# A change to a kernel

A Trainium2 kernel in raw Bass. Each change is traced through the code before it is run; then its result is given, and at the end why.

## The inputs

From the reference program:

~~~python
kernel_name = 'mk_flamingo_gated_d1_seqx_r2_d42bd2'
~~~

The reference program's inputs, by name, type and shape:

~~~text
x: float32 [8, 224, 512]
ctx_1024: float32 [8, 750, 512]
g_xattn: float32 [1]
g_ffn: float32 [1]
L0_xattn_Wq: float32 [512, 512]
L0_xattn_Wkv: float32 [512, 1024]
L0_xattn_Wout: float32 [512, 512]
L0_xattn_gm: float32 [512]
L0_xattn_bm: float32 [512]
L0_xattn_gl: float32 [512]
L0_xattn_bl: float32 [512]
L0_ffn_W_fc: float32 [2048, 512]
L0_ffn_W_proj: float32 [512, 2048]
~~~

## The kernel

This version passes the check below. Parts that the changes do not touch are left out, as marked.

~~~python
from contextlib import ExitStack
import concourse.bass as bass
from concourse import mybir
F32 = mybir.dt.float32
F32R = mybir.dt.float32r
BF16 = mybir.dt.bfloat16
ALU = mybir.AluOpType
ACT = mybir.ActivationFunctionType
AX = mybir.AxisListType
P = 128
EPS = 1e-5
LOWEST = -3.0e38
# ... lines 13 to 15 left out
def flamingo_block(nc, x, ctx_in, g_xattn, g_ffn, Wq, Wkv, Wout, gm, bm, gl, bl, WfcT, WprojT, out):
    B, L, D = x.shape
    T = ctx_in.shape[1]
    F = WfcT.shape[1]
    DH = 64
    HEADS = D // DH
    DC = D // P
    LT = L // 2
    CTX_TILES = 6
    CT = T // CTX_TILES
    TILES = CTX_TILES + 2
    KEYS = T + L
    HALF = (KEYS // 2 + 1) // 2 * 2
    XO = 2
# ... lines 30 to 35 left out
    ROWS = [CT] * CTX_TILES + [LT] * 2
# ... lines 37 to 48 left out
    assert CT * CTX_TILES == T and CT <= P and HALF <= 512 and D == 512
# ... lines 50 to 53 left out
    FINAL = GROUPS - 1
# ... lines 55 to 61 left out
    with keep:
        def sb(stack, name, shape, dt=F32):
            return stack.enter_context(nc.sbuf_tensor(name, shape, dt))
        def sem(name):
            return keep.enter_context(nc.semaphore(name))
# ... lines 67 to 85 left out
        score = keep.enter_context(nc.psum_tensor("score", [P, 4, 512], F32))
        work = [keep.enter_context(nc.psum_tensor(f"work{i}", [P, 512], F32)) for i in range(2)]
        maxes = keep.enter_context(nc.psum_tensor("maxes", [P, 512], F32))
        heads_out = keep.enter_context(nc.psum_tensor("heads_out", [P, 512], F32))
# ... lines 90 to 92 left out
        wq = sb(a, "wq", [P, 2, DC, D], F32R)
        wk = sb(a, "wk", [P, 2, DC, D], F32R)
        wv = sb(a, "wv", [P, 2, DC, D], F32R)
        xT = sb(a, "xT", [P, 2, DC, KEYS + 2 * XO], F32R)
# ... lines 97 to 99 left out
        sb(a, "spare2", [P, 4 * L - D - 16 * XO - P])
# ... lines 101 to 145 left out
        def z_bank(g, i):
            return score[:, i, :] if g == 0 else (work[0], work[1], maxes, heads_out)[i][:, :]
# ... lines 148 to 160 left out
        def kq_bank(c, u, first):
            return work[kq_index(c, u, first) % 2]
        def value_bank(t):
            return work[(t + t // VF) % 2]
        def tile_bank(t):
            return score[:, t % 4, :]
        def out_bank(b, i):
            return (heads_out, maxes)[i][:, :] if isinstance(b, int) else work[i][:, :]
        def up_bank(j):
            return work[j % 2]
# ... lines 171 to 186 left out
        w_hi = sem("w_hi")
        w_lo = [sem(f"w_lo{i}") for i in range(4)]
# ... lines 189 to 197 left out
        ends_hi = sem("ends_hi")
# ... lines 199 to 208 left out
        xhi_done = sem("xhi_done")
        xlo_done = sem("xlo_done")
        kq_mm = sem("kq_mm")
# ... lines 212 to 283 left out
        ENDS = (slice(0, XO), slice(XO + KEYS, KEYS + 2 * XO))
# ... lines 285 to 295 left out
        def _(sp):
# ... lines 297 to 329 left out
            sp.wait_ge(w_lo[0], DC)
            load_weight(2, Wkv[:, D:2 * D], staged[2])
            sp.wait_ge(w_lo[1], DC)
# ... lines 333 to 372 left out
            sp.wait_ge(kq_mm, NA * 12)
# ... lines 374 to 395 left out
        def _(pe):
            def product(bank, lhs, rhs, chunks, passes=PASSES):
                n = 0
                for i, j in passes:
                    for k in range(chunks):
                        mm = pe.matmul(bank, lhs(i, k), rhs(j, k), start=(n == 0),
                                       stop=(n == len(passes) * chunks - 1))
                        n += 1
                return mm
            def transposes(b, g, first=False):
                pe.wait_ge(ln_done, (b - 1) * TILES + 4 * (g + 1))
                for k in range(DC):
                    if g == 1:
                        pe.wait_ge(xlo_done, b * 2 * DC + (k + 1))
                    elif not first:
                        pe.wait_ge(top_done, b * PAIRS * FOLDS - FOLDS - (2 if k < 2 else 0))
                    for t in range(4 * g, 4 * g + 4):
                        at = AT[t] - GROUP_AT[g]
                        mm = pe.transpose(score[:, k, at:at + ROWS[t]], xin[0:ROWS[t], t, k * P:(k + 1) * P],
                                          ident[0:ROWS[t], 0:ROWS[t]])
                    mm.then_inc(tr_done, 1)
            def keys_queries(b, c, us=range(3), first=False):
                cols = slice(c * P, (c + 1) * P)
                for u in us:
                    if c == 0 and u < 2:
                        pe.wait_ge(xlo_done, b * 2 * DC + (4, 8)[u])
                    n = kq_index(c, u, first)
                    if n == 8:
                        pe.wait_ge(v_done, b * VF + 5)
                    elif n == 9:
                        pe.wait_ge(v_lat, b * VL + 1)
                    elif n == 10:
                        pe.wait_ge(v_lat, b * VL + 2)
                    elif n == 11:
                        pe.wait_ge(kq_done, b * 12 + 10)
                    elif n >= 2 or not first:
                        pe.wait_ge(kq_done, b * 12 + (n - 1))
                    bank = kq_bank(c, u, first)
                    ends = XO if with_shift(c, u, first) else 0
                    lo, hi = ((XO - ends, XO + HALF), (XO + HALF, XO + KEYS), (XO + T, XO + KEYS + ends))[u]
                    product(bank[:, 0:hi - lo], lambda i, k: (wk if u < 2 else wq)[:, i, k, cols],
                            lambda i, k: xT[:, i, k, lo:hi], DC).then_inc(kq_mm, 1)
            def values(b, t):
# ... lines 439 to 449 left out
                product(value_bank(t)[0:ROWS[t], :], lambda i, k: xT[:, i, k, XO + AT[t]:XO + AT[t] + ROWS[t]],
                        lambda i, k: wv[:, i, k, :], DC).then_inc(v_mm, 1)
            def scores(b, p, half, first=False, last=False):
# ... lines 453 to 455 left out
                for k in (2 * half, 2 * half + 1):
# ... lines 457 to 460 left out
                    elif p == 3:
                        pe.wait_ge(xlo_done, b * 2 * DC + (3 * DC + 2 * k + 2))
                    elif first:
                        pe.wait_ge(xlo_done, DC + 2 * k + 2)
                    else:
                        pe.wait_ge(top_done, n * FOLDS - (2 if k == 0 else 0))
                    for t in (2 * k, 2 * k + 1):
                        for n_, (i, j) in enumerate(PASSES):
                            for e in range(2):
                                rows = slice(e * DH, (e + 1) * DH)
                                mm = pe.matmul(score[0:ROWS[t], 2 * (k % 2) + e, t % 2 * L:(t % 2 + 1) * L],
                                               kst[rows, s, i, AT[t]:AT[t] + ROWS[t]], qst[rows, s, j, :],
                                               start=(n_ == 0), stop=(n_ == 2))
                    mm.then_inc(s_mm, 1)
# ... lines 475 to 480 left out
            def attend(b, p, bank=heads_out):
                pe.wait_ge(v_done, b * VF + VF)
                if bank is heads_out:
                    pe.wait_ge(on_done, b * PAIRS + p)
                pe.wait_ge(exp_done, b * HEADS + (2 * p + 2))
                for t in range(TILES):
                    if t >= VF:
                        pe.wait_ge(v_lat, b * VL + (t - VF + 1))
                    for e in range(2):
                        h = 2 * p + e
                        mm = pe.matmul(bank[e * DH:(e + 1) * DH, 0:L], vals[0:ROWS[t], t, h * DH:(h + 1) * DH],
                                       probs[0:ROWS[t], h % 4, t * L:(t + 1) * L],
                                       start=(t == 0), stop=(t == TILES - 1))
                mm.then_inc(pv_mm, 1)
            def totals(b, p, bank=heads_out):
                if bank is heads_out:
# ... lines 497 to 499 left out
                for e in range(2):
                    mm = pe.matmul(bank[e * DH:(e + 1) * DH, L:2 * L], ones[0:CT, :],
                                   dsum[0:CT, (2 * p + e) % 4, :], start=True, stop=True)
                mm.then_inc(pv_done, 1)
# ... lines 504 to 510 left out
            def group_transpose(g, i):
                pe.wait_ge(z_done, T0[g] + (i + 1))
                bank = z_bank(g, i)
                for k in range(DC):
                    mm = pe.transpose(bank[:, k * P:(k + 1) * P], zt[:, i, k * P:(k + 1) * P], ident[:, :])
                mm.then_inc(zt_mm, 1)
            def up(g, j, lo=0, hi=len(PASSES)):
# ... lines 518 to 527 left out
                for m in range(lo, hi):
                    w, a_ = PASSES[m]
                    for k in range(DC):
                        mm = pe.matmul(up_bank(j)[:, 0:n], wf[:, w, j, k * P:(k + 1) * P], zT[:, a_, k, 0:n],
                                       start=(m == 0 and k == 0), stop=(m == len(PASSES) - 1 and k == DC - 1))
                if hi == len(PASSES):
                    mm.then_inc(up_mm, 1)
            def down(g, j, ds=range(DC)):
# ... lines 536 to 540 left out
                for d in ds:
                    for m, (w, a_) in enumerate(PASSES):
                        mm = pe.matmul(score[:, d, 0:n], wp[:, w, j, d * P:(d + 1) * P], h_part(g, j, a_)[:, 0:n],
                                       start=(j == 0 and m == 0), stop=(j == FC - 1 and m == 2))
                    if j == FC - 1:
                        mm.then_inc(y_mm, 1)
                    elif d == DC - 1:
                        mm.then_inc(down_mm, 1)
            def batch(b):
# ... lines 550 to 552 left out
                keys_queries(b, 2, (2,))
# ... lines 554 to 559 left out
                keys_queries(b, 3, (0,))
                scores(b, 2, 1)
                keys_queries(b, 3, (1, 2))
# ... lines 563 to 566 left out
                keys_queries(b + 1, 0, (0,))
                max_rows(b, 2)
                scores(b, 3, 0)
                keys_queries(b + 1, 0, (1,))
                scores(b, 3, 1)
                totals(b, 1)
                keys_queries(b + 1, 0, (2,))
                keys_queries(b + 1, 1, (0,))
                attend(b, 2)
                keys_queries(b + 1, 1, (1,))
                max_transposes(b, 3)
                keys_queries(b + 1, 1, (2,))
# ... lines 579 to 581 left out
                keys_queries(b + 1, 2, (0, 1))
# ... lines 583 to 585 left out
                values(b + 1, 1)
                max_transposes(b + 1, 0)
                totals(b, 3)
                scores(b + 1, 1, 0)
                max_rows(b + 1, 0)
                values(b + 1, 2)
                values(b + 1, 3)
                scores(b + 1, 1, 1)
                out_projection(b, False)
            def last_batch(b):
                values(b, 4)
                max_transposes(b, 1)
                values(b, 5)
                max_rows(b, 1)
                keys_queries(b, 2, (2,))
                values(b, 6)
                values(b, 7)
                attend(b, 0)
                totals(b, 0)
                scores(b, 2, 0)
                keys_queries(b, 3, (0,))
                scores(b, 2, 1)
                keys_queries(b, 3, (1, 2))
                for i in range(4):
                    pe.wait_ge(top_done, (b * PAIRS + 2) * FOLDS + (4 if i < 2 else 6))
                    group_transpose(0, i)
                max_transposes(b, 2)
                attend(b, 1)
                max_rows(b, 2)
                totals(b, 1)
                scores(b, 3, 0, last=True)
                up(0, 0)
                scores(b, 3, 1)
                up(0, 1)
                up(0, 2, 0, 2)
                max_transposes(b, 3)
                up(0, 2, 2, 3)
                max_rows(b, 3)
                attend(b, 2)
                up(0, 3)
                up(0, 4)
                attend(b, 3, maxes)
                totals(b, 2)
                totals(b, 3, maxes)
                up(0, 5)
                pe.wait_ge(top_done, NA * PAIRS * FOLDS)
                down(0, 0)
                out_projection(b, True)
                for j in range(1, UPS - LAG):
                    down(0, j)
            def row_product(w, at, ready):
                product(heads_out[:, :], lambda i, k: offsets[:, i, k, at:at + P], lambda i, k: w[:, i, k, :], DC,
                        passes=((0, 0), (1, 0), (0, 1))).then_inc(ready, 1)
            def row_columns(ready, done):
                pe.wait_ge(ready, 1)
                for c in range(DC):
                    mm = pe.transpose(heads_out[:, c * P:(c + 1) * P], vrow[:, c * P:(c + 1) * P], ident[:, :])
                mm.then_inc(done, 1)
            def first_transposes(*ts):
                for t in ts:
                    g = t // 4
                    if t in LN_ACT:
                        pe.wait_ge(ln_act, LN_ACT.index(t) + 1)
                    else:
                        pe.wait_ge(ln_pool, LN_POOL.index(t) + 1)
                    at = AT[t] - GROUP_AT[g]
                    for k in range(DC):
                        if g == 1 and t == 4:
                            pe.wait_ge(xlo_done, k + 1)
                        mm = pe.transpose(score[:, k, at:at + ROWS[t]], xin[0:ROWS[t], t, k * P:(k + 1) * P],
                                          ident[0:ROWS[t], 0:ROWS[t]])
                        if t == 4 * g + 3:
                            mm.then_inc(tr_done, 1)
# ... lines 659 to 673 stand in the diff
            keys_queries(0, 0, (2,), first=True)
            keys_queries(0, 1, (1,), first=True)
            pe.wait_ge(kq_done, 4)
            scores(0, 0, 0, first=True)
            keys_queries(0, 1, (2,), first=True)
            keys_queries(0, 2, (0,), first=True)
            scores(0, 0, 1)
            keys_queries(0, 2, (1,), first=True)
            pe.wait_ge(w_lo[2], DC)
            pe.wait_ge(dshift_done, 2)
            row_product(wv, 0, v_row_mm)
            values(0, 0)
            row_columns(v_row, v_shift_mm)
            values(0, 1)
            pe.wait_ge(v_shift, 1)
            max_transposes(0, 0)
            scores(0, 1, 0)
            max_rows(0, 0)
            values(0, 2)
            values(0, 3)
            scores(0, 1, 1)
            pe.wait_ge(w_lo[3], DC)
            with pe.Fori(0, NA - 1) as b:
                batch(b)
            last_batch(NA - 1)
            def group_transposes(g):
                for i in range(NT[g]):
                    if i < 2:
                        pe.wait_ge(relu_done, g * FC - 1 + i)
                    elif g > 1:
                        pe.wait_ge(fin_done, T0[min(g - 1, SMALL - 1)])
                    group_transpose(g, i)
            def last_down(at, n, bank, back, after):
                if bank == 0:
                    pe.wait_ge(y_done, FINAL * DC + 1)
                d = DC - 1
                for j in range(FC):
                    for m, (w, a_) in enumerate(PASSES):
                        mm = pe.matmul(score[:, bank, 0:n], wp[:, w, j, d * P:(d + 1) * P],
                                       h_part(FINAL, j, a_)[:, at:at + n],
                                       start=(j == 0 and m == 0), stop=(j == FC - 1 and m == 2))
                    if j == FC - 1:
                        mm.then_inc(y_mm, 1)
                    if j == after:
                        unit_back(back)
            def spikes_back(g, *tiles):
                n = TOK[g]
                pe.wait_ge(spk_done, g * 2 + 2)
                if g == FINAL - 1:
                    pe.wait_ge(z_lo, T0[GROUPS])
                for i in tiles:
                    if T0[g] + i >= 2:
                        pe.wait_ge(fin_done, T0[g] + i - 1)
                    bank = spike_bank(T0[g] + i)
                    for k in range(DC):
                        mm = pe.transpose(bank[:, k * P:(k + 1) * P], spikes[:, k * n + i * P:k * n + (i + 1) * P],
                                          ident_b[:, :])
                    mm.then_inc(spkT_mm, 1)
            def unit_back(u):
                d, at, n, _ = UNITS[u]
                pe.wait_ge(spk_done, FINAL * 2 + (u + 1))
                pe.wait_ge(fin_done, T0[FINAL] + u - 1)
                last = spikes[:, d * TG + at:d * TG + at + n]
                bank = spike_bank(T0[FINAL] + u) if u == 0 else (maxes, heads_out)[(T0[FINAL] + u) % 2]
                if u > 0:
                    pe.wait_ge(step_spk, 4 * u)
                for i in range(n // P):
                    tile = slice(i * P, (i + 1) * P)
                    if u == 0:
                        mm = pe.transpose(bank[:, tile], last[:, tile], ident_b[:, :])
                    else:
                        for k in range(5):
                            mm = pe.matmul(bank[:, tile], step_spikes(u)[:, k, tile] if k < 4 else last[:, tile],
                                           ident_b[:, :], start=(k == 0), stop=(k == 4))
                mm.then_inc(spkT_mm, 1)
# ... lines 749 to 810 left out
        def _(act):
# ... lines 812 to 826 left out
            def kq_hi_parts(b, c, *us, first=False):
                s = c % 2
                if not first or c == 2:
                    act.wait_ge(s_mm, b * PAIRS * STEPS_S + (c - 1) * STEPS_S)
                for u in us:
                    act.wait_ge(kq_mm, b * 12 + (kq_index(c, u, first) + 1))
                    bank = kq_bank(c, u, first)
                    ends = XO if with_shift(c, u, first) else 0
                    if ends:
                        done = first_shift if first else late_shift
                        n = FIRST_SHIFTS.index((c, u)) + 1 if first else b * 3 + (LATE_SHIFTS.index((c, u)) + 1)
                        at = 0 if u == 0 else L
                        act.activation(shift[:, u // 2, c, :], bank[:, at:at + ends], ACT.Copy).then_inc(done, 1)
                        act.wait_ge(done, n)
                    if u == 0:
                        act.activation(kst[:, s, 0, 0:HALF], bank[:, ends:ends + HALF], ACT.Identity,
                                       bias=shift[:, 0, c, 0:1]).then_inc(kq_hi, 1)
                    elif u == 1:
                        act.activation(kst[:, s, 0, HALF:T], bank[:, 0:T - HALF], ACT.Identity,
                                       bias=shift[:, 0, c, 0:1])
                        act.activation(kst[:, s, 0, T:KEYS], bank[:, T - HALF:KEYS - HALF], ACT.Identity,
                                       bias=shift[:, 0, c, 1:2]).then_inc(kq_hi, 1)
                    else:
                        act.activation(qst[:, s, 0, :], bank[:, 0:L], ACT.Identity,
                                       bias=shift[:, 1, c, 1:2]).then_inc(kq_hi, 1)
# ... lines 852 to 871 left out
            def hi_chunks(b, g, *ks):
                for k in ks:
                    if g == 0 and k == 0:
                        act.wait_ge(kq_mm, b * 12)
                        act.wait_ge(v_mm, b * TILES)
                    act.wait_ge(tr_done, b * 2 * DC + (g * DC + k + 1))
                    if g == 0:
                        act.activation(xT[:, 0, k, XO:XO + 4 * CT], score[:, k, 0:4 * CT], ACT.Copy,
                                       scale=gain[:, 0, k:k + 1]).then_inc(xhi_done, 1)
                    else:
                        act.activation(xT[:, 0, k, XO + 4 * CT:XO + T], score[:, k, 0:2 * CT], ACT.Copy,
                                       scale=gain[:, 0, k:k + 1])
                        act.activation(xT[:, 0, k, XO + T:XO + KEYS], score[:, k, 2 * CT:2 * CT + L], ACT.Copy,
                                       scale=gain[:, 2, k:k + 1]).then_inc(xhi_done, 1)
# ... lines 886 to 928 left out
            def last_batch(b):
# ... lines 930 to 932 left out
                kq_hi_parts(b, 2, 2)
# ... lines 934 to 938 left out
                kq_hi_parts(b, 3, 0)
                copy_scores(b, 2, 2, 3)
                kq_hi_parts(b, 3, 1, 2)
# ... lines 942 to 967 left out
                heads_hi(b, 3)
                act.wait_ge(pv_done, NA * PAIRS)
                split_weights(7, 8, 9)
                squares(0, 3)
                relus(0, 5)
                split_weights(10, 11)
                squares(0, 4)
                split_weights(12, 13)
                squares(0, 5)
            def batch(b):
                copy_values(b, 3)
                exponentials(b, 1)
                copy_values(b, 4, 5)
                kq_hi_parts(b, 2, 2)
                variances(b + 1, 0)
                variances(b + 1, 1)
                layer_norm(b + 1, 0)
                exponentials(b, 2)
                copy_scores(b, 2, 0, 1)
                exponentials(b, 3)
                kq_hi_parts(b, 3, 0)
                heads_hi(b, 0)
                copy_scores(b, 2, 2, 3)
                layer_norm(b + 1, 1)
                kq_hi_parts(b, 3, 1)
                hi_chunks(b + 1, 0, 0)
                kq_hi_parts(b, 3, 2)
                hi_chunks(b + 1, 0, 1, 2, 3)
                hi_chunks(b + 1, 1, 0, 1, 2, 3)
                kq_hi_parts(b + 1, 0, 0)
                copy_scores(b, 3, 0, 1)
                exponentials(b, 4)
                kq_hi_parts(b + 1, 0, 1)
                copy_scores(b, 3, 2)
                exponentials(b, 5)
                copy_scores(b, 3, 3)
                kq_hi_parts(b + 1, 0, 2)
                heads_hi(b, 1)
                kq_hi_parts(b + 1, 1, 0, 1, 2)
                copy_scores(b + 1, 0, 0, 1)
                exponentials(b, 6)
                exponentials(b, 7)
                copy_scores(b + 1, 0, 2)
                kq_hi_parts(b + 1, 2, 0)
                heads_hi(b, 2)
                copy_scores(b + 1, 0, 3)
                kq_hi_parts(b + 1, 2, 1)
                copy_values(b + 1, 0, 1)
                copy_scores(b + 1, 1, 0, 1)
                heads_hi(b, 3)
                copy_values(b + 1, 2)
                exponentials(b + 1, 0)
                copy_scores(b + 1, 1, 2, 3)
            def split_hi(i, w, *ks):
                for k in ks:
                    if i == 0:
                        act.wait_ge(wk_in[k // 2], 16)
                    else:
                        act.wait_ge(w_in[i], 16)
                    act.activation(w[:, 0, k, :], staged[i][:, k, :], ACT.Copy,
                                   scale=QSCALE if i == 1 else 1.0).then_inc(w_hi, 1)
            def take_row(ready, done):
                act.wait_ge(ready, 1)
                act.activation(vrow[:, :], heads_out[:, :], ACT.Copy).then_inc(done, 1)
            def first_norm(t):
                r = ROWS[t]
                act.wait_ge(first_rstd, t // 2 + 1)
                act.activation(xin[0:r, t, :], xin[0:r, t, :], ACT.Identity, bias=nmr[0:r, t:t + 1],
                               scale=rstd[0:r, t:t + 1]).then_inc(ln_act, 1)
            act.dma_start(xin[EVEN:CT, 0:4, :], first_tiles(0, 4)[EVEN:CT]).then_inc(ends_in[0], 16)
            for i, v in enumerate((gm, bm, gl, bl)):
                act.dma_start(vectors[i * DC:(i + 1) * DC, :],
                              v.rearrange("(k p) -> k p", p=P)).then_inc(vec_in, 16)
# ... lines 1041 to 1046 stand in the diff
            act.wait_ge(gain_ready, 1)
            for end in ENDS:
# ... lines 1049 to 1064 stand in the diff
                           .to_broadcast([P, DC, LT]), ACT.Copy).then_inc(shift_hi, 1)
            kq_hi_parts(0, 0, 1, 2, first=True)
            split_hi(2, wv, 0, 1, 2, 3)
            kq_hi_parts(0, 1, 1, first=True)
            act.wait_ge(pad_ready, 2)
            copy_scores(0, 0, 0, 1, first=True)
            kq_hi_parts(0, 1, 2, first=True)
            copy_scores(0, 0, 2, 3, first=True)
            kq_hi_parts(0, 2, 0, first=True)
            split_hi(3, wo, 0, 1, 2, 3)
            kq_hi_parts(0, 2, 1, first=True)
            take_row(v_row_mm, v_row)
            act.wait_ge(small_in, 32)
            act.activation(gate[:, :], gate_in[:, :], ACT.Tanh).then_inc(gate_half, 1)
            act.wait_ge(w_lo[2], DC)
            act.wait_ge(w_lo[3], DC)
            copy_values(0, 0)
            act.wait_ge(v_shift_mm, 1)
            act.activation(shift[:, 2, :, 0:1], heads_out[:, :].rearrange("p (c r) -> p c r", c=DC)[:, :, LT:LT + 1],
                           ACT.Copy).then_inc(v_shift, 1)
            copy_values(0, 1)
            copy_scores(0, 1, 0, 1, first=True)
            copy_values(0, 2)
            exponentials(0, 0)
            copy_scores(0, 1, 2, 3, first=True)
            act.wait_ge(v_shift, 1)
            with act.Fori(0, NA - 1) as b:
                batch(b)
            last_batch(NA - 1)
            def take_y(g):
                n = TOK[g]
                if g != SMALL:
                    act.wait_ge(spk_done, g * 2)
                act.wait_ge(*lo_ready(len(PIECES) - 1))
                for d in range(DC):
                    act.wait_ge(y_mm, g * DC + (d + 1))
                    act.activation(y_at(g)[:, d * n:(d + 1) * n], score[:, d, 0:n], ACT.Copy).then_inc(y_done, 1)
            def group(g):
                for j in range(UPS if g == 0 else 0, FC):
                    relus(g, j)
                    if g == 0:
                        split_weights(*with_neurons(j)[:1])
                    squares(g, j)
                    if g == 0:
                        split_weights(*with_neurons(j)[1:])
                    if j == MOMENTS[g] + 1:
                        group_variances(g + 1)
                    if j == MOMENTS[g] + 3:
                        group_norm(g + 1)
                group_hi(g + 1, *range(NT[g + 1]))
                take_y(g)
            def final_group():
                for j in range(FC):
                    relus(FINAL, j)
                    squares(FINAL, j)
                act.wait_ge(spk_done, FINAL * 2)
                for u, (d, at, n, bank) in enumerate(UNITS):
                    y = neuron[:, d * TG + at:d * TG + at + n]
                    act.wait_ge(y_mm, FINAL * DC + (u + 1))
                    act.activation(y, score[:, bank, 0:n], ACT.Copy).then_inc(y_done, 1)
                    if u == 0:
                        continue
                    if u > 2:
                        act.wait_ge(spkT_mm, T0[FINAL] + u - 1)
                    for k in range(4):
                        if k == 0:
                            act.wait_ge(y_done, FINAL * DC + (u + 1))
                        else:
                            act.wait_ge(lif, FINAL * LIF_OPS + 12 + 8 * (u - 1) + 2 * k)
                        act.wait_ge(step_spk, max(4 * (u - 1) + k - 1, 0))
                        act.activation(relu[:, k % 2, 0:n], y if k == 0 else mem_at(u, k - 1), ACT.Relu,
                                       bias=eps[:, 2:3], scale=1.0 if k == 0 else -1.0).then_inc(over, 1)
                        act.wait_ge(over, 4 * (u - 1) + k + 1)
                        act.activation(step_spikes(u)[:, k, :], relu[:, k % 2, 0:n], ACT.Sign).then_inc(step_spk, 1)
            for g in range(FINAL):
                group(g)
            final_group()
        @block.vector
        def _(dve):
# ... lines 1144 to 1181 left out
            def kq_lo_parts(b, c, *us, first=False):
                s = c % 2
                for u in us:
                    bank = kq_bank(c, u, first)
                    dve.wait_ge(kq_hi, b * 12 + (kq_index(c, u, first) + 1))
                    if u < 2:
                        parts = ((0, HALF, 0),) if u == 0 else ((HALF, T, 0), (T, KEYS, 1))
                        at = parts[0][0] - (XO if u == 0 and with_shift(c, u, first) else 0)
                        for lo, hi, v in parts:
                            ins = dve.scalar_tensor_tensor(kst[:, s, 1, lo:hi], bank[:, lo - at:hi - at],
                                                           shift[:, 0, c, v:v + 1], kst[:, s, 0, lo:hi].bitcast(F32),
                                                           ALU.add, ALU.subtract)
                        ins.then_inc(kq_done, 1)
                    else:
                        dve.scalar_tensor_tensor(qst[:, s, 1, :], bank[:, 0:L], shift[:, 1, c, 1:2],
                                                 qst[:, s, 0, :].bitcast(F32),
                                                 ALU.add, ALU.subtract).then_inc(kq_done, 1)
# ... lines 1199 to 1214 left out
            def normalise(b, p, bank=heads_out):
# ... lines 1216 to 1219 left out
                dve.reciprocal(on32[:, :], bank[:, L:2 * L]).then_inc(rden_done, 1)
                dve.wait_ge(rden_done, n + 1)
                dve.tensor_tensor(on32[:, :], bank[:, 0:L], on32[:, :], ALU.mult).then_inc(on_done, 1)
# ... lines 1223 to 1235 left out
            def first_statistics(i):
                ts = (2 * i, 2 * i + 1)
                dve.wait_ge(pair_in[i], 16)
                if i < 3:
                    dve.wait_ge(ends_in[i // 2], 16)
                for t in ts:
                    dve.bn_stats(bn[0:ROWS[t], t, :], xin[0:ROWS[t], t, :]).then_inc(bn_done, 1)
                dve.wait_ge(bn_done, ts[-1] + 1)
                dve.tensor_copy(tick[:, 0:1], halfneg[:, 0:1])
                for t in ts:
                    dve.bn_aggr(mv[0:ROWS[t], t, :], bn[0:ROWS[t], t, :]).then_inc(mv_done, 1)
                two = slice(2 * i, 2 * i + 2)
                dve.wait_ge(mv_done, ts[-1] + 1)
                dve.tensor_scalar(nmu[:, two], mv[:, two, 0], -1.0, None, ALU.mult)
                if i < 3:
                    dve.tensor_scalar(ve[:, two], mv[:, two, 1], EPS, None, ALU.add).then_inc(first_ve, 1)
                else:
                    dve.tensor_scalar(ve[:, two], mv[:, two, 1], 1.0 + EPS, EPS * EPS, ALU.mult,
                                      ALU.add).then_inc(first_ve, 1)
            def lo_chunks(b, g):
                for k in range(DC):
                    dve.wait_ge(xhi_done, b * 2 * DC + (g * DC + k + 1))
                    parts = ((0, 4 * CT, 0),) if g == 0 else ((4 * CT, T, 0), (T, KEYS, 2))
                    at = GROUP_AT[g]
                    for lo, hi, v in parts:
                        ins = dve.scalar_tensor_tensor(xT[:, 1, k, XO + lo:XO + hi], score[:, k, lo - at:hi - at],
                                                       gain[:, v, k:k + 1],
                                                       xT[:, 0, k, XO + lo:XO + hi].bitcast(F32),
                                                       ALU.mult, ALU.subtract)
                    ins.then_inc(xlo_done, 1)
# ... lines 1266 to 1296 left out
            def last_batch(b):
# ... lines 1298 to 1300 left out
                kq_lo_parts(b, 2, 2)
# ... lines 1302 to 1306 left out
                kq_lo_parts(b, 3, 0)
                folds(b, 2, 2, 3)
                maxima(b, 2)
                kq_lo_parts(b, 3, 1, 2)
# ... lines 1311 to 1337 left out
                split_weights(10, 11)
                gated_residual(b, 1)
                h_lo_part(0, 4)
                split_weights(12, 13)
                h_lo_part(0, 5)
            def batch(b):
                statistics(b + 1, 0)
                query_maxima(b, 1)
                kq_lo_parts(b, 2, 2)
                statistics(b + 1, 1)
                latent_values(b, 6)
                subtract(b, 2)
                latent_values(b, 7)
                subtract(b, 3)
                normalise(b, 0)
                folds(b, 2, 1)
                heads_lo(b, 0)
                kq_lo_parts(b, 3, 0)
                folds(b, 2, 2, 3)
                maxima(b, 2)
                kq_lo_parts(b, 3, 1)
                lo_chunks(b + 1, 0)
                query_maxima(b, 2)
                kq_lo_parts(b, 3, 2)
                lo_chunks(b + 1, 1)
                subtract(b, 4)
                kq_lo_parts(b + 1, 0, 0)
                folds(b, 3, 1)
                subtract(b, 5)
                kq_lo_parts(b + 1, 0, 1)
                normalise(b, 1)
                folds(b, 3, 2)
                kq_lo_parts(b + 1, 0, 2)
                folds(b, 3, 3)
                maxima(b, 3)
                kq_lo_parts(b + 1, 1, 0)
                heads_lo(b, 1)
                query_maxima(b, 3)
                kq_lo_parts(b + 1, 1, 1, 2)
                subtract(b, 6)
                subtract(b, 7)
                folds(b + 1, 0, 1)
                normalise(b, 2)
                folds(b + 1, 0, 2)
                kq_lo_parts(b + 1, 2, 0)
                heads_lo(b, 2)
                kq_lo_parts(b + 1, 2, 1)
                folds(b + 1, 0, 3)
                maxima(b + 1, 0)
                query_maxima(b + 1, 0)
                normalise(b, 3)
                subtract(b + 1, 0)
                folds(b + 1, 1, 1)
                heads_lo(b, 3)
                subtract(b + 1, 1)
                folds(b + 1, 1, 2, 3)
                gated_residual(b, 0)
                maxima(b + 1, 1)
                gated_residual(b, 1)
            def split_lo(i, w, *ks):
                for k in ks:
                    dve.wait_ge(w_hi, i * DC + (k + 1))
                    dve.scalar_tensor_tensor(w[:, 1, k, :], staged[i][:, k, :], QSCALE if i == 1 else 1.0,
                                             w[:, 0, k, :].bitcast(F32), ALU.mult, ALU.subtract).then_inc(w_lo[i], 1)
            dve.memset(ones[:, :], 1.0).then_inc(const_ready, 1)
            dve.memset(halfneg[:, :], -0.5).then_inc(const_ready, 1)
            dve.memset(mv[:, :, :], 1.0).then_inc(const_ready, 1)
            dve.memset(qmax[:, :], 0.0)
            dve.memset(eps[:, 0:1], EPS)
            dve.memset(eps[:, 2:3], -THRESHOLD)
            dve.memset(eps[:, 1:2], EPS * EPS).then_inc(const_ready, 1)
            dve.wait_ge(const_ready, 4)
            for i in range(2):
# ... lines 1411 to 1428 stand in the diff
            dve.tensor_tensor(offsets[:, 1, :, LT:P], bm_columns, offsets[:, 0, :, LT:P].bitcast(F32), ALU.subtract)
            dve.wait_ge(dshift_done, 1)
            dve.tensor_tensor(offsets[:, 1, :, 0:LT], dshift[:, :].rearrange("p (k o) -> p k o", o=1)
                              .to_broadcast([P, DC, LT]), offsets[:, 0, :, 0:LT].bitcast(F32),
                              ALU.subtract).then_inc(dshift_done, 1)
            kq_lo_parts(0, 0, 1, 2, first=True)
            kq_lo_parts(0, 1, 1, first=True)
            folds(0, 0, 1)
            kq_lo_parts(0, 1, 2, first=True)
            folds(0, 0, 2, 3)
            kq_lo_parts(0, 2, 0, first=True)
            maxima(0, 0)
            kq_lo_parts(0, 2, 1, first=True)
            query_maxima(0, 0)
            subtract(0, 0)
            folds(0, 1, 1)
            subtract(0, 1)
            dve.wait_ge(gate_half, 1)
            dve.tensor_scalar(gate[:, 1:2], gate[:, 1:2], 1.0 / STEPS, None, ALU.mult).then_inc(gate_ready, 1)
            folds(0, 1, 2, 3)
            maxima(0, 1)
            dve.wait_ge(gate_ready, 1)
            dve.wait_ge(v_row, 1)
            dve.wait_ge(v_shift, 1)
            with dve.Fori(0, NA - 1) as b:
                batch(b)
            last_batch(NA - 1)
            def neuron_step(g, u, k):
                if g < FINAL:
                    n = DC * TOK[g] // 2
                    at, cur_at = u * n, 2 * n
                else:
                    d, off, n, _ = UNITS[u]
                    at, cur_at = d * TG + off, DC * TG
                y = y_at(g)[:, at:at + n]
                cur = neuron[:, cur_at:cur_at + n]
                nxt = neuron[:, cur_at + n:cur_at + 2 * n]
                s = spikes[:, at:at + n]
                if u == 0 and k == 0:
                    dve.wait_ge(spkT_mm, T0[g])
                if k == 0:
                    dve.wait_ge(y_done, g * DC + ((u + 1) * (DC // 2) if g < FINAL else u + 1))
                dve.wait_ge(lif, g * LIF_OPS + 12 * u + k)
                if u > 0 and k == 0:
                    dve.wait_ge(spk_done, g * 2 + u)
                if k == 0:
                    ins = dve.tensor_scalar(s, y, THRESHOLD, None, ALU.is_gt)
                elif k == 1:
                    ins = dve.scalar_tensor_tensor(nxt, y, BETA, y, ALU.mult, ALU.add)
                elif k == 2:
                    ins = dve.scalar_tensor_tensor(cur, y, THRESHOLD, nxt, ALU.is_gt, ALU.subtract)
                elif k % 3 == 0:
                    ins = dve.scalar_tensor_tensor(s, cur, -THRESHOLD, s, ALU.is_lt, ALU.add)
                elif k % 3 == 1:
                    ins = dve.scalar_tensor_tensor(nxt, cur, -BETA, y, ALU.mult, ALU.add)
                else:
                    ins = dve.scalar_tensor_tensor(cur, cur, -THRESHOLD, nxt, ALU.is_lt, ALU.subtract)
                ins.then_inc(spk_done if k == 12 else lif, 1)
            def unit_step(u, k):
                d, off, n, _ = UNITS[u]
                at = d * TG + off
                y = neuron[:, at:at + n]
                nxt = neuron[:, DC * TG:DC * TG + n]
                base = FINAL * LIF_OPS + 12 + 8 * (u - 1)
                if k == 0:
                    dve.wait_ge(y_done, FINAL * DC + (u + 1))
                    dve.wait_ge(spk_done, FINAL * 2 + u)
                dve.wait_ge(lif, base + k)
                m = (k - 1) // 2
                if k % 2 and m < 4:
                    q = 4 * (u - 1) + m
                    if q >= 3 and (q - 3) % 4 < 3:
                        dve.wait_ge(over, (q - 3) // 4 * 4 + (q - 3) % 4 + 2)
                if k == 0:
                    ins = dve.scalar_tensor_tensor(nxt, y, BETA, y, ALU.mult, ALU.add)
                elif k == 1:
                    ins = dve.scalar_tensor_tensor(mem_at(u, 0), y, THRESHOLD, nxt, ALU.is_gt, ALU.subtract)
                elif k == 8:
                    ins = dve.tensor_scalar(spikes[:, at:at + n], mem_at(u, 3), -THRESHOLD, None, ALU.is_lt)
                elif k % 2 == 0:
                    ins = dve.scalar_tensor_tensor(nxt, mem_at(u, m), -BETA, y, ALU.mult, ALU.add)
                else:
                    ins = dve.scalar_tensor_tensor(mem_at(u, m), mem_at(u, m - 1), -THRESHOLD, nxt, ALU.is_lt,
# ... lines 1512 to 1525 left out
            def finish_unit(u):
# ... lines 1527 to 1530 left out
                bank = spike_bank(T0[FINAL] + u) if u == 0 else (maxes, heads_out)[(T0[FINAL] + u) % 2]
                dve.scalar_tensor_tensor(f, bank[:, 0:n].rearrange("p (i r) -> p i r", r=P),
# ... lines 1533 to 1589 left out
        def _(pool):
# ... lines 1591 to 1651 left out
            def split_lo(i, w, *ks):
                for k in ks:
                    pool.wait_ge(w_hi, i * DC + (k + 1))
                    pool.tensor_tensor(w[:, 1, k, :], staged[i][:, k, :], w[:, 0, k, :].bitcast(F32),
                                       ALU.subtract).then_inc(w_lo[i], 1)
# ... lines 1657 to 1660 left out
            split_lo(0, wk, 2, 3)
# ... lines 1662 to 1665 left out
            split_lo(2, wv, 0, 1, 2, 3)
            split_lo(3, wo, 0, 1, 2, 3)
# ... lines 1668 to 1697 left out
~~~

## The check

Each version is built for the chip and then run in the instruction-level simulator with its race detector on. The run must end, and the outputs must be finite and agree with the reference within bounds. A version can fail by a data race, a semaphore race, a deadlock, NaN or inf, wrong values, a read of memory that it has not written, or a refusal by the build. The simulator fills memory that was never written with NaN and refuses most reads of bytes that still belong to an earlier tile.

## Change 1, to the kernel above

~~~diff
--- before.py
+++ after.py
@@ -659,15 +659,31 @@
             def warm(n):
                 for i in range(n):
                     pe.transpose(maxes[:, i % DC * P:(i % DC + 1) * P], ident[:, :], ident[:, :])
+            def first_keys():
+                bank = work[0][:, 0:XO + HALF]
+                pe.wait_ge(ends_hi, 2)
+                for k in range(DC):
+                    pe.wait_ge(w_hi, k + 1)
+                    pe.wait_ge(xhi_done, k + 1)
+                    pe.matmul(bank, wk[:, 0, k, 0:P], xT[:, 0, k, 0:XO + HALF], start=(k == 0), stop=False)
+                    warm(3)
+                pe.wait_ge(w_lo[0], DC)
+                for k in range(DC):
+                    pe.matmul(bank, wk[:, 1, k, 0:P], xT[:, 0, k, 0:XO + HALF], start=False, stop=False)
+                for k in range(DC):
+                    pe.wait_ge(xlo_done, k + 1)
+                    mm = pe.matmul(bank, wk[:, 0, k, 0:P], xT[:, 1, k, 0:XO + HALF], start=False, stop=(k == DC - 1))
+                    if k < DC - 1:
+                        warm(3)
+                mm.then_inc(kq_mm, 1)
             pe.wait_ge(ident_ready, 4)
             pe.wait_ge(const_ready, 4)
             pe.wait_ge(vec_in, 64)
             pe.transpose(heads_out[:, 0:4 * DC], vectors[:, :], ident[0:4 * DC, 0:4 * DC]).then_inc(vec_mm, 1)
+            warm(6)
             first_transposes(0, 1, 2, 3)
-            warm(32)
-            pe.wait_ge(w_lo[0], DC)
+            first_keys()
             first_transposes(4, 5, 6, 7)
-            keys_queries(0, 0, (0,), first=True)
             keys_queries(0, 1, (0,), first=True)
             keys_queries(0, 0, (1,), first=True)
             pe.wait_ge(w_lo[1], DC)
@@ -1041,6 +1057,7 @@
             act.dma_start(xin[EVEN:CT, 4:CTX_TILES, :], first_tiles(4, CTX_TILES)[EVEN:CT]).then_inc(ends_in[1], 16)
             act.wait_ge(const_ready, 4)
             act.activation(gate[:, 0:1], halfneg[:, 0:1], ACT.Copy)
+            split_hi(0, wk, 0, 1)
             act.wait_ge(vec_mm, 1)
             act.activation(gain[:, :, :], heads_out[:, 0:4 * DC].rearrange("p (v k) -> p v k", v=4),
                            ACT.Copy).then_inc(gain_ready, 1)
@@ -1049,16 +1066,16 @@
                 act.activation(xT[:, 0, :, end], end_columns, ACT.Copy).then_inc(ends_hi, 1)
             act.activation(offsets[:, 0, :, LT:P], bm_columns, ACT.Copy).then_inc(shift_hi, 1)
             first_norm(0)
-            split_hi(0, wk, 0, 1)
+            split_hi(0, wk, 2, 3)
             first_norm(2)
-            split_hi(0, wk, 2, 3)
             hi_chunks(0, 0, 0, 1, 2, 3)
             first_norm(5)
             first_norm(7)
             split_hi(1, wq, 0, 1)
+            kq_hi_parts(0, 0, 0, first=True)
+            split_hi(1, wq, 2)
             hi_chunks(0, 1, 0, 1, 2, 3)
-            kq_hi_parts(0, 0, 0, first=True)
-            split_hi(1, wq, 2, 3)
+            split_hi(1, wq, 3)
             kq_hi_parts(0, 1, 0, first=True)
             act.wait_ge(dshift_done, 1)
             act.activation(offsets[:, 0, :, 0:LT], dshift[:, :].rearrange("p (k o) -> p k o", o=1)
@@ -1411,18 +1428,19 @@
                 dve.tensor_copy(tick[:, 1 + i:2 + i], halfneg[:, 0:1]).then_inc(x1_done[i], 1)
             first_statistics(0)
             first_statistics(1)
+            split_lo(0, wk, 0, 1)
             dve.wait_ge(gain_ready, 1)
             for i, end in enumerate(ENDS):
                 dve.wait_ge(ends_hi, i + 1)
                 dve.tensor_tensor(xT[:, 1, :, end], end_columns, xT[:, 0, :, end].bitcast(F32), ALU.subtract)
             dve.tensor_tensor(dshift[:, :], gain[:, 3, :], gain[:, 1, :], ALU.subtract).then_inc(dshift_done, 1)
-            split_lo(0, wk, 0, 1)
             first_statistics(2)
             first_statistics(3)
             lo_chunks(0, 0)
-            split_lo(1, wq, 0, 1)
+            split_lo(1, wq, 0)
+            kq_lo_parts(0, 0, 0, first=True)
+            split_lo(1, wq, 1)
             lo_chunks(0, 1)
-            kq_lo_parts(0, 0, 0, first=True)
             split_lo(1, wq, 2, 3)
             kq_lo_parts(0, 1, 0, first=True)
             dve.wait_ge(shift_hi, 2)
~~~

### Trace

1. Hunks in order.
- PE hunk: adds `first_keys()` (`work[0]`, `wk`, `xT`; waits on `ends_hi`, `w_hi`, `xhi_done`, `w_lo[0]`, `xlo_done`; increments `kq_mm`). `warm(32)` becomes `warm(6)` plus `warm(3)` calls into `maxes`. The first key product now precedes `first_transposes(4, 5, 6, 7)`.
- ACT hunk 1: `split_hi(0, wk, 0, 1)` moves ahead of `wait_ge(vec_mm, 1)`.
- ACT hunk 2: wk chunks 2, 3 move ahead of `first_norm(2)`; `kq_hi_parts(0, 0, 0)` moves ahead of `hi_chunks(0, 1, ...)`; wq chunks 2 and 3 are separated.
- DVE hunk: `split_lo(0, wk, 0, 1)` moves ahead of `gain_ready`; `kq_lo_parts(0, 0, 0)` moves ahead of `lo_chunks(0, 1)`; wq chunks 0 and 1 are separated.

2. Does `first_keys` compute the old product with the old shape? The old call used `lo, hi = XO - ends, XO + HALF`. With `ends = XO` that is columns 0 to `XO + HALF`, the new range. Is `with_shift(0, 0, True)` true, its body being left out? `kq_hi_parts(0, 0, 0, first=True)` uses bias `shift[:, 0, c, 0:1]`, and it is the first reader of that column for c = 0. Only the `if ends:` branch in the printed code writes it. With `ends = 0` the passing version would read unwritten bytes, so `ends = 2`. The width is therefore the one already accepted for one bank, and the operands keep their dtypes.

3. Is the bank right? Product (0, 0) was the first one issued and the first consumed, with `kq_mm >= kq_index + 1`, so its index is 0 and `kq_bank` gives `work[0]`. The single `kq_mm` increment is on the last matmul, k = 3. The next product gets index 1, `work[1]`. Counts agree with before.

4. Accumulation. Twelve matmuls run: hi·hi for k = 0..3, lo·hi for k = 0..3, hi·lo for k = 0..3. `start` is true only at k = 0 of the first loop and `stop` only at k = 3 of the last. `warm(3)` transposes sit between them. Can these clear the open group's bits? The Trainium skill's PSUM page says a `first_mm` clear reaches only the 2 KiB bank containing the output. `maxes` and `work[0]` are separate [P, 512] fp32 tensors, one bank each. The open sum in `work[0]` survives. Reads of `maxes` come only later, and later PE writes are in program order behind the warm ones.

5. Data for the first loop. `wk[:, 0, k, 0:P]` is written by ACT with `w_hi`. Increments come in order wk 0, 1, then 2, 3, giving 1..4, and the matmul at k waits k + 1. `xT[:, 0, k, XO:XO+4*CT]` is guarded by `xhi_done >= k + 1`. End columns 0:XO are guarded by `ends_hi >= 2`. Does XO + HALF stay within the group 0 columns? The old wait for u = 0 was `xlo_done >= 4`, which covers group 0 only, and the old product read hi and lo over the same range. Group 1 columns were not read behind any wider guard: group 1 lo chunks could not start before group 1 transposes, but `lo_chunks(0, 1)` stood ahead only of `kq_lo_parts`, not of the product. The old wait thus admitted a read before group 1 was written. The range read is identical.

6. That last remark deserves a correction: in the old order `first_transposes(4..7)` preceded the product, but these write `score`, not `xT`. They supplied no ordering to `xT` group 1, since `hi_chunks(0, 1)` on ACT still had to run. So moving the product before them removes no guard. Loops in `batch` issue `keys_queries(b + 1, 0, (0,))` on the same threshold of 4, consistent with group 0 sufficing.

7. Second and third loops. `wk[:, 1]` comes from DVE (chunks 0, 1) and Pool (2, 3); the wait is for `w_lo[0] >= 4`, the full total. `xT[:, 1, k]` is guarded by `xlo_done >= k + 1`. Its end columns are written by DVE without an increment. The DVE emits them before `lo_chunks(0, 0)`; the Trainium skill calls the VectorE queue strict FIFO with the next op held behind the pipeline drain, and the `xlo_done` increments follow three chunk-sized operations and both statistics calls. The diff leaves that distance intact apart from moving `split_lo(0, wk, 0, 1)` out of it.

8. Deadlock? PE in `first_keys` needs ACT up to `hi_chunks(0, 0, 3)`. ACT before it needs `const_ready`, `wk_in`, `vec_mm` (PE already issued), `gain_ready` (its own), `first_rstd` 1 and 2, and `tr_done` 1..4 from `first_transposes(0..3)`, issued before `first_keys`. `first_norm(5)` and `(7)` need statistics 2 and 3 on DVE. DVE before these needs `w_hi` 1 and 2, from ACT's early split, then `gain_ready` and `ends_hi`. No edge returns to `first_keys`.

9. Does ACT now block on `kq_mm >= 1` in a way that starves PE? `first_keys` needs `xlo_done` 4 from `lo_chunks(0, 0)`, fed by ACT's `hi_chunks(0, 0)`, which precedes. It needs Pool's `split_lo(0, wk, 2, 3)`, waiting `w_hi` 3 and 4, already incremented. Pool lines before it are left out; in the old PE order `w_lo[0]` also preceded `first_transposes(4..)`, so they cannot depend on group 1 transposes. ACT's `wq` 2 and 3, now after `kq_hi_parts`, also followed it or PE's wait before. After `first_keys`, PE transposes 4..7, whose `xlo_done` waits of 1..4 are met; ACT's `hi_chunks(0, 1)` then gets `tr_done` 5..8.

10. DVE's tail: `split_lo(1, wq, 0)` needs `w_hi` 5; `kq_lo_parts(0, 0, 0)` needs `kq_hi` 1; `split_lo(1, wq, 1)` needs 6; `lo_chunks(0, 1)` needs `xhi_done` 5..8; chunks 2, 3 need `w_hi` 7, 8. ACT emits 5, 6, `kq_hi` 1, 7, the four `xhi_done`, 8, then the next `kq_hi`. None waits on DVE's later items: PE's (1, 0) product has n = 1 and no `kq_done` wait. No cycle closes.

11. Early ACT split: can `wk_in[0]` depend on `vec_mm` or `gain_ready`? The SP lines are left out, so this cannot be read. The DVE `x1_done` increments precede the moved `split_lo`, so pacing by those would hold.

12. Bank sharing and reuse. ACT reads `work[0]` after `kq_mm` 1, DVE after `kq_hi` 1. Meanwhile PE writes `work[1]` and `score`. PE's next `work[0]` product, n = 2, waits `kq_done >= 1`. `score[:, k]` is rewritten only after `xlo_done >= k + 1`. `heads_out` is read by ACT after `vec_mm`, while warm writes touch `maxes`.

13. Other reuse. SP reloads through `staged[2]` after `w_lo[0] >= 4`, when ACT, DVE and Pool reads of `staged[0]` are over. `kst` is written a little earlier; `batch` keeps `xT`, `xin` and `kst` live together, so no alias shows. `shift` for (0, 0) keeps its place ahead of (1, 0), so `first_shift` counts stand.

14. Weighing: no fault was found. The riskiest new access is the early hi·hi read of `xT[:, 0, k, 0:XO + HALF]` and `wk[:, 0, k]`; it is closed by `pe.wait_ge(ends_hi, 2)`, `pe.wait_ge(w_hi, k + 1)` and `pe.wait_ge(xhi_done, k + 1)`. The residue is hidden SP and Pool order. The forecast is a pass.

Verdict before the run: it passes the check (chance of passing: 89 in 100).

### Result

The version passed the check. It also gave the right result on a Trainium2 chip.

## Why change 1 passed

A near version failed with a data race:

~~~text
RaceCondition: Single-core race (core 0)
READ(xT) without proper synchronization with prior op WRITE(xT) which is DVE instruction #44, but this READ is only synchronized with DVE instructions through #43.
Prior Instruction I-5343 : DVE TensorTensor wait:S[ends_hi]>=1 out=[dt.float32r@xT_set+3912:[[7824, 128], [978, 4], [1, 2]]] in=[dt.float32@gain_set+4:[[16, 128], [1, 4], [8, 2]], dt.float32@xT_set:[[7824, 128], [978, 4], [1, 2]]] op=AluOpType.subtract 
[cut]
~~~

From that version to this one (the hunks that bear on the fault; 4 others are left out):

~~~diff
--- before.py
+++ after.py
@@ -1413,7 +1430,4 @@
             first_statistics(1)
             split_lo(0, wk, 0, 1)
-            first_statistics(2)
-            first_statistics(3)
-            lo_chunks(0, 0)
             dve.wait_ge(gain_ready, 1)
             for i, end in enumerate(ENDS):
@@ -1421,11 +1435,13 @@
                 dve.tensor_tensor(xT[:, 1, :, end], end_columns, xT[:, 0, :, end].bitcast(F32), ALU.subtract)
             dve.tensor_tensor(dshift[:, :], gain[:, 3, :], gain[:, 1, :], ALU.subtract).then_inc(dshift_done, 1)
-            split_lo(1, wq, 0, 1)
+            first_statistics(2)
+            first_statistics(3)
+            lo_chunks(0, 0)
+            split_lo(1, wq, 0)
+            kq_lo_parts(0, 0, 0, first=True)
+            split_lo(1, wq, 1)
             lo_chunks(0, 1)
-            kq_lo_parts(0, 0, 0, first=True)
             split_lo(1, wq, 2, 3)
             kq_lo_parts(0, 1, 0, first=True)
-            kq_lo_parts(0, 0, 1, 2, first=True)
-            kq_lo_parts(0, 1, 1, first=True)
             dve.wait_ge(shift_hi, 2)
             dve.tensor_tensor(offsets[:, 1, :, LT:P], bm_columns, offsets[:, 0, :, LT:P].bitcast(F32), ALU.subtract)
~~~

The delicate place is the third loop of `first_keys`. It reads `xT[:, 1, k, 0:XO + HALF]` behind `pe.wait_ge(xlo_done, k + 1)`. Columns 0:XO of that half are written by the DVE `tensor_tensor` over `ENDS`, which carries no increment. The wait covers this write only because the DVE issues it before `lo_chunks(0, 0)`, whose operations raise `xlo_done`.

The near version issued `lo_chunks(0, 0)` first and the end columns after it. Its last product input wait, `xlo_done` at 4, therefore reached only the last chunk operation. The message fits: the write is #44, the read is ordered through #43, and the output offset 3912 is 4 × 978, the start of the second half of `xT`, with 2 columns per chunk. The printed part of the message does not name the reading instruction; it is likely `keys_queries(0, 0, (0,), first=True)`, which reads from column 0.

The deciding rule comes from the message and the code: a semaphore wait covers the DVE instructions up to the one that increments, not later ones. `pe.wait_ge(ends_hi, 2)` covers only ACT's hi end columns. The accumulation group is also sound: `warm` writes `maxes`, another bank, and by the PSUM skill page `first_mm` clears bits only in its own bank.

The trace in hindsight. The forecast was right. Step 7 decided it: the DVE emits the end columns before `lo_chunks(0, 0)`. One detail there is false: "the `xlo_done` increments follow three chunk-sized operations". The first increment, enough for k = 0, comes with the first chunk operation, with none before it; only the fourth follows three. The ordering holds at that first one too. The step's appeal to the drain and to distance is also no ground for the order: the message counts which DVE instruction the wait reaches, not how many operations lie between. The other recounted values stand: `kq_mm` 1, `w_hi` 1 to 8, `tr_done` 5 to 8, `kq_done` 1. Steps 9, 11 and 13 rested partly on left-out SP and Pool lines, and step 2 inferred `with_shift`. The result settles that hidden order for the checker; the chip run gave the right result as well.

To carry over. When DVE work is reordered around an operation that has no increment of its own, check that each cross-engine reader's wait is met by an increment issued after that operation, as with the end columns of `xT` and `xlo_done`.
